# A change to a kernel

A Trainium2 kernel in raw Bass for eight cores. Each change is traced through the code before it is run; then its result is given, and at the end why.

## The inputs

From the reference program:

~~~python
kernel_name = 'mk_seq_preln_d1_jaxref_2048_0d474c'
def setup_inputs(seed: int = 0):
    np.random.seed(seed)
    _w = jnp.asarray
    def _L0_attn_setup():
        import jax, jax.numpy as jnp
        import numpy as np
        HID = 2048
        EXPAND = 2
        INTER = EXPAND * HID
        NH = 64
        HD = 64
        NG = 8
        SS = 128
        CK = 4
        CH = 256
        EPS = 1e-06
        CONV_DIM = INTER + 2 * NG * SS
        PROJ = INTER + CONV_DIM + NH
        B_SZ, SEQ = (2, 2048)
        def segment_sum(x):
            T = x.shape[-1]
            x = jnp.repeat(x[..., None], T, axis=-1)
            x = jnp.where(jnp.tril(jnp.ones((T, T), dtype=bool), k=-1), x, 0.0)
            s = jnp.cumsum(x, axis=-2)
            return jnp.where(jnp.tril(jnp.ones((T, T), dtype=bool), k=0), s, -jnp.inf)
        key = jax.random.key(seed)
        ks = jax.random.split(key, 6)
        sc = 0.02
        return {'input_states': jax.random.normal(ks[0], (B_SZ, SEQ, HID), dtype=jnp.float32), 'in_proj_w': jax.random.normal(ks[1], (HID, PROJ), dtype=jnp.float32) * sc, 'conv_w': jax.random.normal(ks[2], (CK, 1, CONV_DIM), dtype=jnp.float32) * sc, 'conv_b': jnp.zeros((CONV_DIM,), dtype=jnp.float32), 'dt_bias': jnp.ones((NH,), dtype=jnp.float32), 'A_log': jnp.log(jnp.arange(1, NH + 1, dtype=jnp.float32)), 'D': jnp.ones((NH,), dtype=jnp.float32), 'norm_w': jnp.ones((INTER,), dtype=jnp.float32), 'out_proj_w': jax.random.normal(ks[3], (INTER, HID), dtype=jnp.float32) * sc}
    _L0_attn_in = _L0_attn_setup()
    def _L0_ffn_setup():
        import jax, jax.numpy as jnp
        import numpy as np
        D_MODEL = 2048
        D_EXPERT = 8192
        EPS = 1e-08
        def ternary_quant(w):
            scale = jnp.mean(jnp.abs(w)) + EPS
            q = jnp.clip(jnp.round(w / scale), -1.0, 1.0) * scale
            return w + jax.lax.stop_gradient(q - w)
        key = jax.random.key(seed)
        k_x, k_up, k_gate, k_down = jax.random.split(key, 4)
        std_in = 1.0 / np.sqrt(D_MODEL)
        std_exp = 1.0 / np.sqrt(D_EXPERT)
        return {'x': jax.random.normal(k_x, (4, 2048, D_MODEL), dtype=jnp.float32), 'W_up': jax.random.normal(k_up, (D_EXPERT, D_MODEL), dtype=jnp.float32) * std_in, 'W_gate': jax.random.normal(k_gate, (D_EXPERT, D_MODEL), dtype=jnp.float32) * std_in, 'W_down': jax.random.normal(k_down, (D_MODEL, D_EXPERT), dtype=jnp.float32) * std_exp}
    _L0_ffn_in = _L0_ffn_setup()
    _d = {
        "L0_attn_input_states": _L0_attn_in["input_states"],
        "L0_attn_in_proj_w": _L0_attn_in["in_proj_w"],
        "L0_attn_conv_w": _L0_attn_in["conv_w"],
        "L0_attn_conv_b": _L0_attn_in["conv_b"],
        "L0_attn_dt_bias": _L0_attn_in["dt_bias"],
        "L0_attn_A_log": _L0_attn_in["A_log"],
        "L0_attn_D": _L0_attn_in["D"],
        "L0_attn_norm_w": _L0_attn_in["norm_w"],
        "L0_attn_out_proj_w": _L0_attn_in["out_proj_w"],
        "L0_ffn_W_up": _L0_ffn_in["W_up"],
        "L0_ffn_W_gate": _L0_ffn_in["W_gate"],
        "L0_ffn_W_down": _L0_ffn_in["W_down"],
    }
    _x0 = _d["L0_attn_input_states"]
    _d["L0_attn_input_states"] = jax.random.normal(jax.random.fold_in(jax.random.key(seed), 1), (8, 2048, 2048), dtype=_x0.dtype)
    del _x0
    return _d
~~~

## The kernel

This version passes the check below. Parts that the changes do not touch are left out, as marked.

~~~python
import numpy as np
import ml_dtypes
import concourse.bass as bass
import concourse.mybir as mybir
from contextlib import ExitStack
from concourse.bass_utils import run_bass_kernel_spmd
F32 = mybir.dt.float32
BF16 = mybir.dt.bfloat16
AF = mybir.ActivationFunctionType
ALU = mybir.AluOpType
AX = mybir.AxisListType
T = 2048
DM = 2048
INTER = 4096
NH, HDIM, NG, SSZ = 64, 64, 8, 128
CONV_DIM = 6144
PROJ = 10304
# ... lines 18 to 23 left out
def make_consts():
# ... lines 25 to 34 left out
    st = np.zeros((128, 128), np.float32)
# ... lines 36 to 38 left out
class K:
# ... lines 40 to 42 left out
    def sb(self, name, cols, dt, rows=128):
# ... lines 44 to 46 left out
    def vb(self, kb, cols):
        o = int(kb * 512)
        return self.M[:, o:o + cols]
    def vf(self, kb, cols):
        return self.vb(kb, 2 * cols).bitcast(F32)
    def build(self):
        nc = self.nc
        inp = lambda n, s, d=F32: nc.dram_tensor(n, list(s), d, kind="ExternalInput").ap()
        scr = lambda n, s, d: nc.dram_tensor(n, list(s), d, kind="Internal").ap()
        self.x_in = inp("x", (T, DM))
        self.wps = inp("wps", (80, 128, 2048))
        self.wdt_in = inp("wdt", (128, 1024))
# ... lines 59 to 61 left out
        self.wd_in = inp("wd", (64, 128, 2048))
        self.M = self.sb("arena", 204 * 512, BF16)
        const_in = [
# ... lines 65 to 74 stand in the diff
        c, src = {}, {}
        for n, w, d, r, kb in const_in:
            if kb is None:
                c[n] = self.sb("c_" + n, w, d, r)[:, :]
            else:
                c[n] = self.vb(kb, w) if d == BF16 else self.vf(kb, w)
            if n not in src:
                src[n] = inp(n, (r, w), d)
            self.consts.append((c[n], src[n]))
        self.c = c
# ... lines 85 to 104 stand in the diff
        self.pt = [self.pb[6].bitcast(BF16), self.pb[7].bitcast(BF16)]
        self.s_phase = self.sem("phase_done")
        self.declare()
        with nc.Block() as blk:
            @blk.tensor
# ... lines 110 to 117 stand in the diff
                self.pe_ffn(e)
            @blk.vector
# ... lines 120 to 127 stand in the diff
                self.dve_ffn(e)
            @blk.scalar
            def _(e):
# ... lines 131 to 138 stand in the diff
                self.act_ffn(e)
            @blk.gpsimd
# ... lines 141 to 147 stand in the diff
                self.pool_ffn(e)
            @blk.sync
# ... lines 150 to 156 stand in the diff
                self.sp_out(e)
                self.sp_ffn(e)
        self.ctx.close()
        return nc
    def join(self, e):
        self.phase += 1
        e.drain().then_inc(self.s_phase, 1)
# ... lines 164 to 169 stand in the diff
        self.s_vl = s("vector_job_landed")
        self.s_vjob = s("vector_job_done")
        self.s_wow = s("wo_written")
        self.s_jd = [s(f"down_job_landed{i}") for i in range(4)]
        self.s_djob = s("down_job_done")
        self.s_red = s("sums_reduced")
# ... lines 176 to 184 stand in the diff
        self.s_lnevA = s("ln1_evicted_scalar")
        self.s_wdt = s("wdt_landed")
        self.s_dtV = s("dt_vector_step")
        self.s_dtA = s("dt_scalar_step")
        self.s_dtP = s("dt_matmul_done")
        self.s_tab = s("decay_tables_written")
# ... lines 191 to 200 left out
        self.s_dmm = s("decay_exponents_done")
        self.s_sm = [s("decay_rows_landed0"), s("decay_rows_landed1")]
# ... lines 203 to 242 left out
        self.s_ow = [s(f"out_written{i}") for i in range(4)]
        self.s_gram = s("y_squares_done")
# ... lines 245 to 322 stand in the diff
        return self.feats()[:, j, :]
    def feats(self):
        return self.vb(112, 9216).rearrange("p (j c) -> p j c", j=6)
    def gates(self):
        return self.vb(130, 6144).rearrange("p (j c) -> p j c", j=4)
# ... lines 328 to 330 left out
    def acc(self, v):
        return self.vf(148.25 + 2.0625 * (v % 2), 514)
    def at(self, kb, q, cols):
        w = cols * 2 / 1024
        return self.vb(kb + w * (q % 2), cols)
# ... lines 336 to 343 left out
    def mov(self, q):
        return self.at(169, q, 1024)
    def stat(self, q):
        return self.at(173, q, 128)
# ... lines 348 to 367 left out
    def hg(self, k, q):
        o = 384 * (q // 16 % 2) + 128 * k + q % 16 * 8
        return self.vf(193, 768)[:, o:o + 8]
# ... lines 371 to 374 left out
    def slabs_of(self, hf):
        return range(5 * hf, 5 * hf + 5)
    def steps_of(self, m, hf):
        return [(i, q) for i, q in enumerate(range(4 * m - 5 + 2 * hf, 4 * m - 3 + 2 * hf))
                if 0 <= q < 128]
    def pos(self, q):
        return q * 128 % 1536
# ... lines 382 to 394 stand in the diff
                     start=True, stop=True).then_inc(self.s_dtP, 1)
        for b in range(2):
# ... lines 397 to 403 stand in the diff
    def dve_dt(self, e):
# ... lines 405 to 410 stand in the diff
                        ).then_inc(self.s_dtV, 1)
        e.wait_ge(self.s_dtA, 3)
        e.scalar_tensor_tensor(self.t2, self.t1, 0.0, self.t2, ALU.max, ALU.add
                               ).then_inc(self.s_dtV, 1)
        e.wait_ge(self.s_dtV, 2)
        e.tensor_tensor(h16(self.t1), h16(self.t2),
# ... lines 417 to 424 stand in the diff
        e.wait_ge(self.s_dtV, 5)
# ... lines 426 to 438 stand in the diff
        e.wait_ge(self.s_dtP, 4)
# ... lines 440 to 447 stand in the diff
                e.wait_ge(self.s_spt, 1)
            else:
                e.wait_ge(self.s_dtA, 3 + k)
            e.dma_start(out=self.tab_s.transpose([2, 1, 0, 3])[k],
                        in_=self.tabs[k].rearrange("p (g c) -> p g c", g=8)).then_inc(self.s_tab, 16)
        for k in (3, 0, 1, 2):
            if k == 3:
                e.wait_ge(self.s_dtA, 7)
# ... lines 456 to 470 stand in the diff
                ahead = dict(self.steps_of(m, hf + 1))
# ... lines 472 to 477 stand in the diff
                        self.pe_x2(e, steps[0])
                    if 2 <= i < 4 and i - 2 in ahead:
# ... lines 480 to 482 left out
    def pe_slab(self, e, m, j):
# ... lines 484 to 491 left out
        for k in range(16):
            mm = e.matmul(self.pb[n % 3], w[:, k * 128:(k + 1) * 128],
                          self.xlnT()[:, k, tb * 512:(tb + 1) * 512],
                          start=(k == 0), stop=(k == 15))
        mm.then_inc(self.s_dn, 1)
    def tr_bank(self):
        return self.pb[3].bitcast(BF16)
    def scores(self):
        return self.pb[3][:, 320:448]
    def pe_x1(self, e, m, q):
# ... lines 502 to 505 left out
        for j in range(5):
            e.transpose(self.tr_bank()[:, j * 128:(j + 1) * 128], self.feat(j)[:, p:p + 128],
                        self.c["ident_b"])
# ... lines 509 to 514 stand in the diff
        for b in range(2):
            e.matmul(self.pb[4 + b].rearrange("p (h l) -> p h l", h=4), self.c["ident_b"],
                     self.c["mask_neg"].unsqueeze(1).broadcast_to([128, 4, 128]),
                     start=True, stop=False)
        for b in range(2):
            mm = e.matmul(self.pb[4 + b], self.stat(q), self.mov(q)[:, b * 512:(b + 1) * 512],
                          start=False, stop=True)
        mm.then_inc(self.s_dmm, 1)
    def pe_x2(self, e, q):
# ... lines 524 to 533 left out
        for h in range(8):
            y = self.pb[6][:, (h // 2) * 128:(h // 2 + 1) * 128]
            mm = e.matmul(y, self.hsdt(q)[:, h * 128:(h + 1) * 128],
                          self.Mbuf(q)[:, h * 128:(h + 1) * 128], start=False,
                          stop=(c == 0 and h == 7))
            if c:
                mm = e.matmul(y, self.Spad(q)[:, h * 128:(h + 1) * 128],
                              self.Chbuf(q)[:, h * 128:(h + 1) * 128], start=False,
                              stop=(h == 7))
        mm.then_inc(self.s_y, 1)
# ... lines 544 to 546 left out
        e.matmul(self.pb[7], self.btm(q), self.hsdec(q), start=True, stop=True
                 ).then_inc(self.s_x2, 1)
    def dve_fused(self, e):
        for i in range(2):
            e.memset(self.hsdt(i), 0.0)
# ... lines 552 to 557 stand in the diff
                steps = dict(self.steps_of(m, hf))
                v = 6 * m + 3 * hf
# ... lines 560 to 572 left out
                    self.dve_m(e, steps[1])
                if 0 in steps:
# ... lines 575 to 580 stand in the diff
                    self.dve_conv(e, v + 2)
                last = steps.get(1)
# ... lines 583 to 591 left out
    def dve_conv(self, e, v):
# ... lines 593 to 595 left out
        for i, k in enumerate((0, 2, 3)):
            if i:
                e.wait_ge(self.s_cv, 4 * v + i)
            e.scalar_tensor_tensor(a[:, lo:hi], x[:, lo + k:hi + k], self.cw(v, k), a[:, lo:hi],
                                   ALU.mult, ALU.add).then_inc(self.s_cv, 1)
# ... lines 601 to 604 left out
    def dve_tr(self, e, q):
# ... lines 606 to 611 left out
        e.tensor_tensor(self.hsdt_heads(q),
                        self.tr_bank()[:, 0:512].rearrange("p (a x d) -> p a x d", a=4, x=2),
                        self.hg(0, q).rearrange("p (a x) -> p a x", a=4).unsqueeze(3)
                        .broadcast_to([128, 4, 2, 64]), ALU.mult).then_inc(self.s_trd, 1)
    def dve_ch(self, e, q):
# ... lines 617 to 619 left out
        e.tensor_tensor(h8(self.Chbuf(q)), h8(self.eac(q)),
                        self.feat(5)[:, p:p + 128].unsqueeze(1).broadcast_to([128, 8, 128]),
                        ALU.mult).then_inc(self.s_ch, 1)
# ... lines 623 to 629 left out
    def dve_y(self, e, q):
# ... lines 631 to 635 left out
        e.tensor_tensor(self.yf(q).rearrange("p (j l) -> p j l", j=4),
                        self.pb[6].rearrange("p (j l) -> p j l", j=4),
                        self.gates()[:, :, p:p + 128], ALU.mult).then_inc(self.s_yev, 1)
# ... lines 639 to 641 left out
        if c:
            e.wait_ge(self.s_smul, q - q // 16 * 2)
            e.wait_ge(self.s_scast, self.n_upd(q - 1))
            e.tensor_add(self.S32(), self.Stmp(), self.pb[7]).then_inc(self.s_sadd, 1)
        else:
            if q:
                e.wait_ge(self.s_scast, self.n_upd(q - 1))
# ... lines 649 to 668 stand in the diff
                    self.act_silu(e, v)
                    self.act_evict(e, v + 1, n + 2)
                    self.load_job(e, job + 3)
                if 0 in ahead:
                    self.act_exp(e, ahead[0])
# ... lines 674 to 690 stand in the diff
        return self.vf((104, 196, 200)[i % 3], 1024)
    def job_out(self, i):
        return self.vb((104, 196, 200)[i % 3], 1024)
    def wo_half(self, dram, w):
        return dram[w // 2 * 128:w // 2 * 128 + 128, w % 2 * 1024:w % 2 * 1024 + 1024]
    def sum_col(self, t, half):
        o = 128 * (t % 2) + t // 2 * 2 + half
        return self.sums[:, o:o + 1]
    def load_job(self, e, i):
        n, k = divmod(i, 3)
        if n >= 64:
            return
        if k == 2 and n:
            e.wait_ge(self.s_wow, 16 * n)
        elif n:
            e.wait_ge(self.s_job, i - 2)
        src = self.wo_half(self.wo, n) if k == 2 else self.wtile(2 * n + k)[:, 0:1024]
        e.dma_start(out=self.job_buf(i), in_=src).then_inc(self.s_jl[k], 16)
    def act_job(self, e, i):
        n, k = divmod(i, 3)
        e.wait_ge(self.s_jl[k], 16 * (n + 1))
        if k < 2:
            e.activation(self.job_out(i), self.job_buf(i), AF.Abs,
                         accum_out=self.sum_col(2 * n + k, 0)).then_inc(self.s_job, 1)
        else:
            e.activation(self.job_out(i), self.job_buf(i), AF.Identity,
                         scale=self.c["nwcol"][:, n // 2:n // 2 + 1]).then_inc(self.s_job, 1)
    def store_wo(self, e, i):
        e.wait_ge(self.s_job, i + 1)
        e.dma_start(out=self.wo_half(self.wo_b, i // 3), in_=self.job_out(i)
                    ).then_inc(self.s_wow, 16)
    def dve_job(self, e, q):
        e.wait_ge(self.s_vl, 16 * (q + 1))
        e.tensor_reduce(self.sum_col(q, 1), self.vf(108, 1024), axis=AX.X, op=ALU.add,
                        apply_absolute_value=True).then_inc(self.s_vjob, 1)
    def load_dve_job(self, e, q):
        if q:
            e.wait_ge(self.s_vjob, q)
        e.dma_start(out=self.vf(108, 1024), in_=self.wtile(q)[:, 1024:2048]).then_inc(self.s_vl, 16)
    def act_evict(self, e, v, n):
# ... lines 731 to 735 left out
        e.activation(self.xc(v)[:, 3:515], self.pb[n % 3], AF.Copy).then_inc(self.s_rel, 1)
        e.wait_ge(self.s_rel, n + 1)
        e.activation(self.acc(v)[:, lo:hi], self.xc(v)[:, lo + 1:hi + 1], AF.Identity,
                     scale=self.cw(v, 1), bias=self.c["convb"][:, s:s + 1]).then_inc(self.s_tap, 1)
# ... lines 740 to 761 left out
    def act_exp(self, e, q):
        e.wait_ge(self.s_dmm, q + 2)
        if q >= 2:
            e.wait_ge(self.s_m, q - 1)
        e.activation(self.Ebuf(q), self.P[:, 2048:3072], AF.Exp).then_inc(self.s_exp, 1)
    def act_state(self, e, q):
# ... lines 768 to 770 left out
        e.activation(self.Spad(q + 1).rearrange("p (a x d) -> p a x d", a=4, x=4)[:, :, 0:4:3, :],
                     self.S32().rearrange("p (a x d) -> p a x d", a=4, x=2), AF.Copy
                     ).then_inc(self.s_scast, 1)
    def load_w(self, e, s):
# ... lines 775 to 786 stand in the diff
                    if i == 0:
                        self.pool_smult(e, q)
# ... lines 789 to 791 left out
                if m % 4 == 3 and m < 32:
                    for j in self.slabs_of(hf):
# ... lines 794 to 797 left out
    def pool_step(self, e, m, q):
# ... lines 799 to 802 left out
        e.tensor_tensor(self.dhs(q).rearrange("p (j l) -> p j l", j=4),
                        self.feats()[:, 0:4, p:p + 128],
                        self.c["dcol"][:, 4 * g:4 * g + 4].unsqueeze(2).broadcast_to([128, 4, 128]),
                        ALU.mult).then_inc(self.s_dh, 1)
        e.wait_ge(self.s_trd, 3 * q + 3)
        self.wait_tables(e, q)
        e.tensor_tensor(self.hsdec(q).rearrange("p (a x d) -> p a x d", a=4, x=2),
                        self.hsdt_heads(q),
                        self.hg(1, q).rearrange("p (a x) -> p a x", a=4).unsqueeze(3)
                        .broadcast_to([128, 4, 2, 64]), ALU.mult).then_inc(self.s_hdec, 1)
    def pool_smult(self, e, q):
# ... lines 814 to 818 left out
        e.tensor_tensor(self.Stmp().rearrange("p (h d) -> p h d", h=8),
                        self.S32().rearrange("p (h d) -> p h d", h=8),
                        self.hg(2, q).unsqueeze(2).broadcast_to([128, 8, 64]),
                        ALU.mult).then_inc(self.s_smul, 1)
    def sp_fused(self, e):
        self.load_tables(e, 0)
        for i in range(2):
            self.load_decays(e, i)
            self.load_eac(e, i)
        self.load_dve_job(e, 0)
        for q in range(2, 4):
            self.load_decays(e, q)
        for q in range(128):
            if q < 127:
                self.load_dve_job(e, q + 1)
# ... lines 834 to 846 left out
    def load_tables(self, e, g):
        e.dma_start(out=self.vf(193, 768)[:, 384 * (g % 2):384 * (g % 2) + 384],
                    in_=self.tab_s[g].rearrange("p k c -> p (k c)")).then_inc(self.s_tg[g % 2], 16)
    def load_decays(self, e, q):
# ... lines 851 to 868 stand in the diff
    def yn_buf(self, tt):
        return self.vb(176 + 8 * (tt % 2), 4096)
    def xr_buf(self, tt):
        return self.vf(160 + 8 * (tt % 2), 2048)
    def xl2(self):
        return self.vb(192, 2048)
    def xT(self):
        return self.vb(128, 16384).rearrange("p (t k c) -> p t k c", t=8, k=16)
# ... lines 877 to 890 left out
        for tt in range(16):
# ... lines 892 to 902 left out
    def pe_out_mm(self, e, u, k):
        tt, db = divmod(u, 4)
        y = self.yn_buf(tt)[:, k * 128:(k + 1) * 128]
        mm = e.matmul(self.pb[u % 5], y, self.wo_slab(k)[:, db * 512:(db + 1) * 512],
                      start=(k == 0), stop=(k == 31))
        if k == 31:
            mm.then_inc(self.s_omm, 1)
        if db == 0:
            mm = e.matmul(self.gram(tt), y, y, start=(k == 0 and tt != 1),
                          stop=(k == 31 and tt != 0))
            if k == 31:
                mm.then_inc(self.s_gram, 1)
# ... lines 915 to 939 left out
    def pe_ln2_transpose(self, e, tt, banks):
        e.wait_ge(self.s_oxl, tt + 1)
        for k in range(16):
            tr = e.transpose(banks[k // 8][:, (k % 8) * 128:(k % 8 + 1) * 128],
                             self.xl2()[:, k * 128:(k + 1) * 128], self.c["ident_b"])
            if k % 8 == 7:
                tr.then_inc(self.s_otr, 1)
    def dve_out(self, e):
        st = self.st2
# ... lines 949 to 951 left out
        for tt in range(16):
# ... lines 953 to 956 left out
            e.scalar_tensor_tensor(self.gram(tt), self.gram(tt), 1.0, self.c["ident_b"], ALU.mult,
                                   ALU.mult, accum_out=st[:, 36:37]).then_inc(self.s_gex, 1)
            e.wait_ge(self.s_xr[tt % 2], 16 * (tt // 2 + 1))
            e.wait_ge(self.s_rms, 2 * tt + 2)
            for db in range(4):
# ... lines 962 to 967 left out
                e.scalar_tensor_tensor(xb[:, db * 512:(db + 1) * 512], self.pb[u % 5],
                                       st[:, 38:39], xb[:, db * 512:(db + 1) * 512],
                                       ALU.mult, ALU.add).then_inc(self.s_oadd, 1)
# ... lines 971 to 974 left out
            e.bn_aggr(st[:, 32:34], st[:, 0:24]).then_inc(self.s_ost, 1)
# ... lines 976 to 978 left out
            e.tensor_scalar(self.xl2(), xb, st[:, 32:33], st[:, 34:35],
                            ALU.subtract, ALU.mult).then_inc(self.s_oxl, 1)
# ... lines 981 to 990 left out
    def act_ln2_evict(self, e, tt, banks):
        e.wait_ge(self.s_otr, 2 * tt + 2)
        self.wait_x2_free(e, tt)
        e.activation(self.x2_dst(tt)[:, 8:16, :], banks[1].rearrange("p (k c) -> p k c", c=128),
                     AF.Copy).then_inc(self.s_oevA, 1)
    def act_scales(self, e, lo, hi, bank):
        c = self.c_scal
        e.wait_ge(self.s_sum, lo // 2 + 1)
        e.activation(c[:, lo:hi], bank[:, 0:hi - lo], AF.Identity, scale=1.0 / (DE * DM),
                     bias=self.c["eps128"][:, 0:1]).then_inc(self.s_scl, 1)
# ... lines 1001 to 1003 left out
        if lo == 0:
            e.activation(c[:, 7:8], c[:, 0:1], AF.Copy, scale=-1.0).then_inc(self.s_scal, 1)
# ... lines 1006 to 1008 left out
    def act_out(self, e):
# ... lines 1010 to 1012 left out
        st = self.st2
        self.act_scales(e, 0, 2, self.pb[6])
        for tt in range(16):
            e.wait_ge(self.s_gex, tt + 1)
            e.activation(st[:, 37:38], st[:, 36:37], AF.Ln, scale=1.0 / INTER,
                         bias=self.c["eps128"][:, 2:3]).then_inc(self.s_rms, 1)
# ... lines 1019 to 1021 left out
            e.activation(st[:, 38:39], st[:, 37:38], AF.Exp, scale=-0.5).then_inc(self.s_rms, 1)
# ... lines 1023 to 1038 left out
            e.activation(st[:, 34:35], st[:, 35:36], AF.Exp, scale=-0.5).then_inc(self.s_rstd, 1)
# ... lines 1040 to 1043 left out
        for tt in range(16):
# ... lines 1045 to 1064 left out
    def wait_used(self, e, u):
        half, n = divmod(u, 96)
        m = n - 64
        if m >= 0 and m % 8 == 7:
            e.wait_ge(self.s_dmm2, 32 * half + (m // 8 + 1) * 8)
        else:
            e.wait_ge(self.s_wused, 92 * half + n + 1 - max(m, 0) // 8)
# ... lines 1072 to 1083 left out
    def quantise(self, e, t):
# ... lines 1085 to 1097 left out
        e.scalar_tensor_tensor(self.ring(t), w, self.c_scal[:, 10 + mi:11 + mi], self.ring(t),
                               ALU.is_lt, ALU.subtract).then_inc(self.s_q, 1)
# ... lines 1100 to 1108 left out
    def wait_tiles(self, e, half, t):
# ... lines 1110 to 1113 left out
    def pe_unit0(self, e):
# ... lines 1115 to 1118 left out
        for blk in range(2):
# ... lines 1120 to 1124 left out
            for part in range(2):
                self.wait_tiles(e, 0, part)
                for k in range(16):
                    mm = e.matmul(self.pb[4 + 2 * part + blk],
# ... lines 1129 to 1131 left out
                if blk and part == 0:
                    mm.then_inc(self.s_umm, 1)
        mm.then_inc(self.s_wused, 1)
    def pe_ffn(self, e):
        for half in range(2):
            for n in range(64):
# ... lines 1138 to 1152 left out
                for part in range(2):
# ... lines 1154 to 1156 left out
                    self.wait_tiles(e, half, t)
                    for k in range(16):
                        for blk in range(2):
                            mm = e.matmul(self.pb[b + 2 * part + blk],
# ... lines 1161 to 1163 left out
                    if part == 0:
                        mm.then_inc(self.s_umm, 1)
                mm.then_inc(self.s_wused, 1)
            for m in range(32):
                db, g8 = divmod(m, 8)
                for i in range(2):
                    self.wait_tiles(e, half, 128 + 2 * m + i)
                for j in range(8):
# ... lines 1172 to 1175 left out
                    elif g8 == 0 and j % 4 == 0:
                        e.wait_ge(self.s_h, 64 * half + 63 + j // 4)
                    for es in range(8):
                        mm = e.matmul(self.pb[tt], self.h(8 * g8 + es)[:, tt * 128:(tt + 1) * 128],
                                      self.ring(2 * m + es // 4)[:, (es % 4) * 512:(es % 4 + 1) * 512],
                                      start=(g8 == 0 and es == 0), stop=(g8 == 7 and es == 7))
                    if g8 == 7:
                        mm.then_inc(self.s_dmm2, 1)
                if g8 < 7:
                    mm.then_inc(self.s_wused, 1)
    def dve_ffn(self, e):
        for half in range(2):
            for n in range(64):
# ... lines 1189 to 1192 left out
                e.wait_ge(self.s_usil, 64 * half + n + 1)
                self.wait_used(e, 96 * half + n)
                e.tensor_mul(self.h(n), self.h(n), self.P[:, (b + 2) * 512:(b + 4) * 512]
                             ).then_inc(self.s_h, 1)
            for m in range(32):
# ... lines 1198 to 1201 left out
                if g8 == 7:
                    for j in range(8):
# ... lines 1204 to 1206 left out
                        e.scalar_tensor_tensor(self.x1_piece(v), self.pb[(j + 4) % 8],
                                               self.c_scal[:, 6:7], self.x1_piece(v),
                                               ALU.mult, ALU.add).then_inc(self.s_dnev, 1)
    def out_piece(self, dram, v):
        half, db, j = v // 32, v // 8 % 4, v % 8
# ... lines 1212 to 1232 left out
    def act_ffn(self, e):
        for half in range(2):
            for n in range(64):
                b = self.up_banks(n)
                e.wait_ge(self.s_umm, 64 * half + n + 1)
                e.activation(self.h(n), self.P[:, b * 512:(b + 2) * 512], AF.Silu,
                             scale=self.c_scal[:, 7:8]).then_inc(self.s_usil, 1)
# ... lines 1240 to 1271 left out
def prep_base(L0_attn_in_proj_w, L0_attn_conv_w, L0_attn_conv_b, L0_attn_dt_bias,
# ... lines 1273 to 1280 left out
    wdt = np.asarray(L0_attn_in_proj_w, np.float32)[:, PROJ - NH:].reshape(16, 128, NH)
# ... lines 1282 to 1307 left out
~~~

## The check

Each version is built for the chip and then run in the instruction-level simulator with its race detector on. The run must end, and the outputs must be finite and agree with the reference within bounds. A version can fail by a data race, a semaphore race, a deadlock, NaN or inf, wrong values, a read of memory that it has not written, or a refusal by the build. The simulator fills memory that was never written with NaN and refuses most reads of bytes that still belong to an earlier tile.

## Change 1, to the kernel above

~~~diff
--- before.py
+++ after.py
@@ -65,10 +65,10 @@
             ("ident_b", 128, BF16, 128, None), ("eps128", 4, F32, 128, None),
             ("ones_f", 128, F32, 128, None),
             ("convw", NSLAB * 4, F32, 128, None), ("convb", NSLAB, F32, 128, None),
-            ("mask_neg", 128, BF16, 128, None), ("dtb128", NH, F32, 128, 145.25),
+            ("mask_neg", 128, BF16, 128, None), ("dtb128", NH, F32, 128, 174.5),
             ("dcol", 32, F32, 128, None), ("nwcol", 32, F32, 128, None),
-            ("cums_pos", 128, F32, 128, 144), ("rev_strict", 128, F32, 128, 144.5),
-            ("alog128", NH, F32, 128, 145.5),
+            ("cums_pos", 128, F32, 128, 173.5), ("rev_strict", 128, F32, 128, 174),
+            ("alog128", NH, F32, 128, 152.75),
             ("minus_rows", 128, BF16, 128, 173), ("minus_rows", 128, BF16, 128, 173.25),
             ("head_ind", 1024, BF16, 128, 169), ("head_ind", 1024, BF16, 128, 171)]
         self.consts = []
@@ -85,20 +85,20 @@
         self.out = nc.dram_tensor("out", [T, DM], F32, kind="ExternalOutput").ap()
         self.tern_s = scr("tern_s", (192, 128, 2048), BF16)
         self.wo_b = scr("wo_b", (INTER, DM), BF16)
-        self.dec_s = scr("dec_s", (8, 2, 8, 3, 8, 128), BF16)
-        self.eac_s = scr("eac_s", (8, 2, 8, 8, 128), BF16)
+        self.dec_s = scr("dec_s", (8, 2, 3, 64, 128), BF16)
+        self.eac_s = scr("eac_s", (8, 2, 64, 128), BF16)
         self.tab_s = scr("tab_s", (8, 128, 3, 128), F32)
         self.ynT_s = scr("ynT_s", (16, 128, 32, 128), BF16)
         self.x1_s = scr("x1_s", (T, DM), F32)
         self.x2T_s = scr("x2T_s", (128, 8, 16, 128), BF16)
-        self.c_expa = self.vf(145.75, NH)
+        self.c_expa = self.vf(152.5, NH)
         self.sums = self.sb("abs_sums", 256, F32)
         self.c_scal = self.sb("c_scal", 16, F32)
         self.st2 = self.sb("ln_stats", 80, F32)
         self.t1, self.t2 = self.vf(153, 1024), self.vf(157, 1024)
         self.wdt = self.vb(161, 1024)
         self.r1 = self.vf(165, 1024)
-        self.tabs = [self.vf(o, 1024) for o in (196, 200, 161)]
+        self.tabs = [self.vf(o, 1024) for o in (192, 108, 161)]
         self.split = [self.vb(o, 1024) for o in (181, 183, 189, 191)]
         self.P = self.ctx.enter_context(nc.psum_tensor("pb", [128, 4096], F32))
         self.pb = [self.P[:, i * 512:(i + 1) * 512] for i in range(8)]
@@ -110,8 +110,6 @@
             def _(e):
                 self.phase = 0
                 self.pe_ln1(e)
-                self.join(e)
-                self.pe_dt(e)
                 self.pe_fused(e)
                 self.join(e)
                 self.pe_out(e)
@@ -120,8 +118,6 @@
             def _(e):
                 self.phase = 0
                 self.dve_ln1(e)
-                self.join(e)
-                self.dve_dt(e)
                 self.dve_fused(e)
                 self.join(e)
                 self.dve_out(e)
@@ -131,8 +127,6 @@
                 self.phase = 0
                 self.act_consts(e)
                 self.act_ln1(e)
-                self.join(e)
-                self.act_dt(e)
                 self.act_fused(e)
                 self.join(e)
                 self.act_out(e)
@@ -141,7 +135,6 @@
             def _(e):
                 self.phase = 0
                 self.pool_ln1(e)
-                self.join(e)
                 self.pool_fused(e)
                 self.join(e)
                 self.pool_out(e)
@@ -150,7 +143,6 @@
             def _(e):
                 self.phase = 0
                 self.sp_ln1(e)
-                self.join(e)
                 self.sp_dt(e)
                 self.sp_fused(e)
                 self.join(e)
@@ -164,6 +156,7 @@
         e.wait_ge(self.s_phase, 5 * self.phase)
     def declare(self):
         s = self.sem
+        self.s_first = s("first_const_landed")
         self.s_const = s("const_landed")
         self.s_jl = [s(f"job_landed{i}") for i in range(3)]
         self.s_job = s("job_done")
@@ -176,9 +169,10 @@
         self.s_sum = s("sums_broadcast")
         self.s_scl = s("mean_done")
         self.s_scal = s("scales_ready")
-        self.s_x = [s(f"x_landed{i}") for i in range(3)]
+        self.s_x = [s(f"x_landed{i}") for i in range(4)]
         self.s_lnst = s("ln1_stat_step")
         self.s_lnrs = s("ln1_rstd_step")
+        self.s_lnb = s("ln1_bias_done")
         self.s_lnx = s("ln1_normed")
         self.s_lntr = s("ln1_transposed")
         self.s_lnevV = s("ln1_evicted_vector")
@@ -245,78 +239,105 @@
         self.s_gex = s("y_squares_taken")
         self.s_rms = s("rms_step")
     def act_consts(self, e):
-        for dst, src in self.consts:
+        for dst, src in self.consts[:2]:
+            e.dma_start(out=dst, in_=src).then_inc(self.s_first, 16)
+        e.wait_ge(self.s_first, 32)
+    def pool_consts(self, e):
+        for dst, src in self.consts[2:]:
             e.dma_start(out=dst, in_=src).then_inc(self.s_const, 16)
-        e.wait_ge(self.s_const, 16 * len(self.consts))
-        e.activation(self.c_expa[:, :], self.c["alog128"], AF.Exp)
+    def wait_consts(self, e):
+        e.wait_ge(self.s_const, 16 * (len(self.consts) - 2))
     def wtile(self, t):
         if t >= 128:
             return self.wd_in[t - 128]
         return (self.wg_in if t % 2 else self.wu_in)[t // 2]
     def x_buf(self, tt):
-        return self.vf(112 + 8 * (tt % 3), 2048)
+        return self.vf(112 + 8 * (tt % 4), 2048)
     def xl1(self, tt):
-        return self.vb(136 + 4 * (tt % 2), 2048)
+        return self.vb((181, 192)[tt % 2], 2048)
+    def st1(self, tt):
+        return self.vf(189 + 0.25 * (tt % 4), 64)
     def xlnT(self):
         return self.vb(0, 32768).rearrange("p (k c) -> p k c", k=16)
     def ln1_bank(self, tt, half):
-        return self.pb[4 + 2 * (tt % 2) + half].bitcast(BF16)
+        return self.pb[2 * (tt % 2) + half].bitcast(BF16)
     def sp_ln1(self, e):
         for tt in range(16):
-            if tt >= 3:
-                e.wait_ge(self.s_lnx, tt - 2)
+            if tt >= 4:
+                e.wait_ge(self.s_lnx, tt - 3)
             e.dma_start(out=self.x_buf(tt), in_=self.x_in[tt * 128:(tt + 1) * 128, :]
-                        ).then_inc(self.s_x[tt % 3], 16)
+                        ).then_inc(self.s_x[tt % 4], 16)
     def dve_ln1(self, e):
-        for tt in range(17):
+        for tt in range(18):
             if tt < 16:
-                st = self.st2[:, 40 * (tt % 2):40 * (tt % 2) + 40]
+                st = self.st1(tt)
                 xs = self.x_buf(tt)
-                e.wait_ge(self.s_x[tt % 3], 16 * (tt // 3 + 1))
+                e.wait_ge(self.s_x[tt % 4], 16 * (tt // 4 + 1))
                 for b in range(4):
                     e.bn_stats(st[:, 6 * b:6 * b + 6], xs[:, b * 512:(b + 1) * 512]
                                ).then_inc(self.s_lnst, 1)
                 e.wait_ge(self.s_lnst, 5 * tt + 4)
                 e.bn_aggr(st[:, 32:34], st[:, 0:24]).then_inc(self.s_lnst, 1)
-            if tt:
-                self.dve_ln1_evict(e, tt - 1)
-            if tt < 16:
-                e.wait_ge(self.s_lnrs, 2 * tt + 2)
-                if tt >= 2:
-                    e.wait_ge(self.s_lntr, 2 * tt - 2)
-                e.tensor_scalar(self.xl1(tt), xs, st[:, 32:33], st[:, 34:35],
-                                ALU.subtract, ALU.mult).then_inc(self.s_lnx, 1)
+            if 0 < tt < 17:
+                st = self.st1(tt - 1)
+                e.wait_ge(self.s_lnrs, 2 * tt)
+                e.tensor_scalar(st[:, 36:37], st[:, 32:33], st[:, 34:35], -1.0, ALU.mult, ALU.mult
+                                ).then_inc(self.s_lnb, 1)
+            if tt > 1:
+                self.dve_ln1_evict(e, tt - 2)
     def dve_ln1_evict(self, e, tt):
         e.wait_ge(self.s_lntr, 2 * tt + 1)
         e.tensor_copy(self.xlnT()[:, 0:8, tt * 128:(tt + 1) * 128],
                       self.ln1_bank(tt, 0).rearrange("p (k c) -> p k c", c=128)
                       ).then_inc(self.s_lnevV, 1)
     def act_ln1(self, e):
-        for tt in range(17):
+        for tt in range(18):
             if tt < 16:
-                st = self.st2[:, 40 * (tt % 2):40 * (tt % 2) + 40]
+                st = self.st1(tt)
                 e.wait_ge(self.s_lnst, 5 * tt + 5)
                 e.activation(st[:, 35:36], st[:, 33:34], AF.Ln, bias=self.c["eps128"][:, 1:2]
                              ).then_inc(self.s_lnrs, 1)
                 e.wait_ge(self.s_lnrs, 2 * tt + 1)
                 e.activation(st[:, 34:35], st[:, 35:36], AF.Exp, scale=-0.5
                              ).then_inc(self.s_lnrs, 1)
-            if tt:
-                e.wait_ge(self.s_lntr, 2 * tt)
-                e.activation(self.xlnT()[:, 8:16, (tt - 1) * 128:tt * 128],
-                             self.ln1_bank(tt - 1, 1).rearrange("p (k c) -> p k c", c=128), AF.Copy
+            if 0 < tt < 17:
+                st = self.st1(tt - 1)
+                e.wait_ge(self.s_lnb, tt)
+                if tt > 2:
+                    e.wait_ge(self.s_lntr, 2 * tt - 4)
+                e.activation(self.xl1(tt - 1), self.x_buf(tt - 1), AF.Identity, scale=st[:, 34:35],
+                             bias=st[:, 36:37]).then_inc(self.s_lnx, 1)
+            if tt > 1:
+                e.wait_ge(self.s_lntr, 2 * tt - 2)
+                e.activation(self.xlnT()[:, 8:16, (tt - 2) * 128:(tt - 1) * 128],
+                             self.ln1_bank(tt - 2, 1).rearrange("p (k c) -> p k c", c=128), AF.Copy
                              ).then_inc(self.s_lnevA, 1)
     def pe_ln1(self, e):
-        for tt in range(16):
-            e.wait_ge(self.s_lnx, tt + 1)
-            if tt >= 2:
-                e.wait_ge(self.s_lnevV, tt - 1)
-                e.wait_ge(self.s_lnevA, tt - 1)
-            for k in range(16):
-                tr = e.transpose(self.ln1_bank(tt, k // 8)[:, (k % 8) * 128:(k % 8 + 1) * 128],
-                                 self.xl1(tt)[:, k * 128:(k + 1) * 128], self.c["ident_b"])
-                if k % 8 == 7:
-                    tr.then_inc(self.s_lntr, 1)
+        e.wait_ge(self.s_first, 32)
+        for tt in range(17):
+            if tt < 16:
+                e.wait_ge(self.s_lnx, tt + 1)
+                if tt >= 2:
+                    e.wait_ge(self.s_lnevV, tt - 1)
+                    e.wait_ge(self.s_lnevA, tt - 1)
+                for k in range(16):
+                    tr = e.transpose(self.ln1_bank(tt, k // 8)[:, (k % 8) * 128:(k % 8 + 1) * 128],
+                                     self.xl1(tt)[:, k * 128:(k + 1) * 128], self.c["ident_b"])
+                    if k % 8 == 7:
+                        tr.then_inc(self.s_lntr, 1)
+            if tt == 1:
+                e.wait_ge(self.s_wdt, 16)
+            if tt:
+                self.pe_dt_raw(e, tt - 1)
+    def pe_dt_raw(self, e, tt):
+        e.wait_ge(self.s_lnevV, tt + 1)
+        e.wait_ge(self.s_lnevA, tt + 1)
+        for k in range(16):
+            mm = e.matmul(self.pb[6 + tt // 8][:, (tt % 8) * 64:(tt % 8 + 1) * 64],
+                          self.xlnT()[:, k, tt * 128:(tt + 1) * 128],
+                          self.wdt[:, k * 64:(k + 1) * 64], start=(k == 0), stop=(k == 15))
+        if tt == 15:
+            mm.then_inc(self.s_dmm, 1)
     def w_slot(self, s):
         return self.vb(64 + 4 * (s % NW), 2048)
     def feat(self, j):
@@ -382,13 +403,6 @@
     def n_upd(self, q):
         return 15 * (q // 16) + min(q % 16, 14) + 1
     def pe_dt(self, e):
-        e.wait_ge(self.s_wdt, 16)
-        for tt in range(16):
-            for k in range(16):
-                mm = e.matmul(self.pb[6 + tt // 8][:, (tt % 8) * 64:(tt % 8 + 1) * 64],
-                              self.xlnT()[:, k, tt * 128:(tt + 1) * 128],
-                              self.wdt[:, k * 64:(k + 1) * 64], start=(k == 0), stop=(k == 15))
-        mm.then_inc(self.s_dmm, 1)
         e.wait_ge(self.s_dtV, 3)
         for b in range(2):
             e.matmul(self.pb[4 + b], self.c["rev_strict"], self.t1[:, b * 512:(b + 1) * 512],
@@ -397,7 +411,9 @@
             e.matmul(self.pb[6 + b], self.c["ones_f"], self.t1[:, b * 512:(b + 1) * 512],
                      start=True, stop=True).then_inc(self.s_dtP, 1)
         for b in range(8):
-            mm = e.matmul(self.pb[b // 4][:, (b % 4) * 128:(b % 4 + 1) * 128],
+            if b == 4:
+                e.wait_ge(self.s_dtA, 4)
+            mm = e.matmul(self.pb[3 + b // 4][:, (b % 4) * 128:(b % 4 + 1) * 128],
                           self.t1[:, b * 128:(b + 1) * 128], self.c["cums_pos"],
                           start=True, stop=True)
         mm.then_inc(self.s_dtP, 1)
@@ -405,6 +421,7 @@
         sp = self.tabs[0]
         h16 = lambda t: t.rearrange("p (c h) -> p c h", c=16)
         h168 = lambda t: t.rearrange("p (c g h) -> p c g h", c=16, g=8)
+        self.wait_consts(e)
         e.wait_ge(self.s_dmm, 1)
         e.tensor_tensor(h16(self.t1), h16(self.P[:, 3072:4096]),
                         self.c["dtb128"].unsqueeze(1).broadcast_to([128, 16, 64]), ALU.add
@@ -417,8 +434,9 @@
                         self.c_expa[:, :].unsqueeze(1).broadcast_to([128, 16, 64]), ALU.mult
                         ).then_inc(self.s_dtV, 1)
         e.tensor_copy(self.by_group(sp), h168(self.t2)).then_inc(self.s_spt, 1)
+    def dve_dt_split(self, e):
         e.wait_ge(self.s_dtA, 7)
-        e.tensor_tensor(self.r1, self.P[:, 0:1024], self.split[0], ALU.subtract
+        e.tensor_tensor(self.r1, self.P[:, 1536:2560], self.split[0], ALU.subtract
                         ).then_inc(self.s_dtV, 1)
         e.wait_ge(self.s_dtV, 4)
         e.tensor_copy(self.split[1], self.r1).then_inc(self.s_dtV, 1)
@@ -426,13 +444,16 @@
         e.tensor_tensor(self.split[2], self.r1, self.split[1], ALU.subtract
                         ).then_inc(self.s_dtV, 1)
     def act_dt(self, e):
-        h168 = lambda t: t.rearrange("p (c g h) -> p c g h", c=16, g=8)
+        self.wait_consts(e)
+        e.activation(self.c_expa[:, :], self.c["alog128"], AF.Exp)
         e.wait_ge(self.s_dtV, 1)
         e.activation(self.t2, self.t1, AF.Abs).then_inc(self.s_dtA, 1)
         e.wait_ge(self.s_dtA, 1)
         e.activation(self.t2, self.t2, AF.Exp, scale=-1.0).then_inc(self.s_dtA, 1)
         e.wait_ge(self.s_dtA, 2)
         e.activation(self.t2, self.t2, AF.Ln, bias=self.c["eps128"][:, 3:4]).then_inc(self.s_dtA, 1)
+    def act_dt_tables(self, e):
+        h168 = lambda t: t.rearrange("p (c g h) -> p c g h", c=16, g=8)
         e.wait_ge(self.s_dtP, 2)
         e.activation(self.by_group(self.tabs[1]), h168(self.P[:, 2048:3072]), AF.Exp, scale=-1.0
                      ).then_inc(self.s_dtA, 1)
@@ -440,8 +461,8 @@
         e.activation(self.by_group(self.tabs[2]), h168(self.P[:, 3072:4096]), AF.Exp, scale=-1.0
                      ).then_inc(self.s_dtA, 1)
         e.wait_ge(self.s_dtP, 5)
-        e.activation(self.split[3], self.P[:, 0:1024], AF.Exp, scale=-1.0).then_inc(self.s_dtA, 1)
-        e.activation(self.split[0], self.P[:, 0:1024], AF.Copy).then_inc(self.s_dtA, 1)
+        e.activation(self.split[3], self.P[:, 1536:2560], AF.Exp, scale=-1.0).then_inc(self.s_dtA, 1)
+        e.activation(self.split[0], self.P[:, 1536:2560], AF.Copy).then_inc(self.s_dtA, 1)
     def sp_dt(self, e):
         for k in range(3):
             if k == 0:
@@ -456,15 +477,11 @@
             elif k:
                 e.wait_ge(self.s_dtV, 4 + k)
             for cp in range(2):
-                for g in range(8):
-                    r = cp * 64 + g * 8
-                    src = self.split[k][r:r + 8, :].rearrange("h (c l) -> h c l", c=8)
-                    dst = self.eac_s[:, cp, g] if k == 3 else self.dec_s[:, cp, g, k]
-                    e.dma_start(out=dst.transpose([1, 0, 2]), in_=src).then_inc(self.s_tab, 16)
-        e.wait_ge(self.s_tab, 16 * 67)
+                src = self.split[k][cp * 64:cp * 64 + 64, :].rearrange("h (c l) -> h c l", c=8)
+                dst = self.eac_s[:, cp] if k == 3 else self.dec_s[:, cp, k]
+                e.dma_start(out=dst.transpose([1, 0, 2]), in_=src).then_inc(self.s_tab, 16)
+        e.wait_ge(self.s_tab, 16 * 11)
     def pe_fused(self, e):
-        e.wait_ge(self.s_dtA, 7)
-        e.wait_ge(self.s_dtV, 4)
         for m in range(34):
             for hf in range(2):
                 steps = dict(self.steps_of(m, hf))
@@ -472,6 +489,8 @@
                 for i, j in enumerate(self.slabs_of(hf)):
                     if m < 32:
                         self.pe_slab(e, m, j)
+                    if m + hf == 0 and i == 2:
+                        self.pe_dt(e)
                     if i < 2 and i in steps:
                         self.pe_x1(e, m, steps[i])
                     if i == 2 and 0 in steps:
@@ -509,6 +528,9 @@
         e.matmul(self.scores(), self.feat(4)[:, p:p + 128], self.feat(5)[:, p:p + 128],
                  start=True, stop=True).then_inc(self.s_x1, 1)
     def pe_decay(self, e, q):
+        if q == 0:
+            e.wait_ge(self.s_dtA, 7)
+            e.wait_ge(self.s_dtV, 4)
         e.wait_ge(self.s_sm[q % 2], 32 * (q // 2 + 1))
         if q:
             e.wait_ge(self.s_exp, q)
@@ -552,6 +574,7 @@
             e.memset(self.Spad(i), 0.0).then_inc(self.s_clr, 1)
         for v in range(6):
             e.memset(self.xc(v), 0.0).then_inc(self.s_clr, 1)
+        self.dve_dt(e)
         last = None
         for m in range(34):
             for hf in range(2):
@@ -575,6 +598,8 @@
                     self.dve_y(e, steps[0])
                 if m < 32:
                     self.dve_conv(e, v + 1)
+                    if v == 0:
+                        self.dve_dt_split(e)
                 if 1 in steps:
                     self.dve_job(e, steps[1])
                 if m < 32:
@@ -649,20 +674,19 @@
             e.tensor_copy(self.S32(), self.pb[7]).then_inc(self.s_sadd, 1)
     def act_fused(self, e):
         e.wait_ge(self.s_clr, 8)
-        e.wait_ge(self.s_tab, 16 * 67)
-        for i in range(3):
-            self.load_job(e, i)
+        self.act_dt(e)
         last = None
         for m in range(34):
             for hf in range(2):
                 steps, ahead = dict(self.steps_of(m, hf)), dict(self.steps_of(m, hf + 1))
-                v, n, job = 6 * m + 3 * hf, 10 * m + 5 * hf, 3 * (2 * m + hf)
+                v, n, job = 6 * m + 3 * hf, 10 * m + 5 * hf, 3 * (2 * m + hf) - 3
                 if m < 32:
                     self.act_evict(e, v, n)
                 if last is not None:
                     self.act_state(e, last)
                 if m < 32:
-                    self.act_job(e, job)
+                    if job >= 0:
+                        self.act_job(e, job)
                     self.act_gate(e, n + 1)
                     if 0 < job:
                         self.load_job(e, job + 2)
@@ -674,17 +698,28 @@
                 if 0 in steps:
                     self.act_state(e, steps[0])
                 if m < 32:
-                    self.act_job(e, job + 1)
+                    if job >= 0:
+                        self.act_job(e, job + 1)
+                    else:
+                        self.act_dt_tables(e)
                     self.act_evict(e, v + 2, n + 3)
                     self.load_job(e, job + 4)
                 if 1 in ahead:
                     self.act_exp(e, ahead[1])
                 if m < 32:
-                    self.act_job(e, job + 2)
+                    if job >= 0:
+                        self.act_job(e, job + 2)
                     self.act_gate(e, n + 4)
-                    self.store_wo(e, job + 2)
+                    if job >= 0:
+                        self.store_wo(e, job + 2)
+                    else:
+                        self.load_job(e, 2)
                     self.act_silu(e, v + 1)
                     self.act_silu(e, v + 2)
+                elif m == 32 and hf == 0:
+                    for i in range(3):
+                        self.act_job(e, job + i)
+                    self.store_wo(e, job + 2)
                 last = steps.get(1)
         e.wait_ge(self.s_wow, 16 * 64)
     def job_buf(self, i):
@@ -775,12 +810,13 @@
         e.dma_start(out=self.w_slot(s), in_=self.wps[s]).then_inc(self.s_wl[s % NW], 16)
     def pool_ln1(self, e):
         e.dma_start(out=self.wdt, in_=self.wdt_in).then_inc(self.s_wdt, 16)
+        self.pool_consts(e)
         for s in range(NW):
             if s in (0, 3):
                 e.wait_ge(self.s_lnx, 8 + 5 * (s // 3))
             self.load_w(e, s)
     def pool_fused(self, e):
-        e.wait_ge(self.s_tab, 16 * 67)
+        e.wait_ge(self.s_tab, 16 * 11)
         for m in range(34):
             for hf in range(2):
                 for i, q in self.steps_of(m, hf):
@@ -851,18 +887,16 @@
         g, c = divmod(q, 16)
         if q >= 2:
             e.wait_ge(self.s_dmm, q)
-        e.dma_start(out=self.stat(q)[0:24, :],
-                    in_=self.dec_s[c // 2, c % 2, g].rearrange("k h l -> (k h) l")
-                    ).then_inc(self.s_sm[q % 2], 16)
-        e.dma_start(out=self.mov(q)[24:27, :],
-                    in_=self.dec_s[c // 2, c % 2, g].rearrange("k h l -> k (h l)")
+        rows = self.dec_s[c // 2, c % 2][:, 8 * g:8 * g + 8, :]
+        e.dma_start(out=self.stat(q)[0:24, :], in_=rows).then_inc(self.s_sm[q % 2], 16)
+        e.dma_start(out=self.mov(q)[24:27, :], in_=rows.rearrange("k h l -> k (h l)")
                     ).then_inc(self.s_sm[q % 2], 16)
     def load_eac(self, e, q):
         g, c = divmod(q, 16)
         if q >= 2:
             e.wait_ge(self.s_ch, q - 1)
         e.dma_start(out=self.eac(q),
-                    in_=self.eac_s[c // 2, c % 2, g].rearrange("h l -> (h l)").unsqueeze(0)
+                    in_=self.eac_s[c // 2, c % 2, 8 * g:8 * g + 8].rearrange("h l -> (h l)").unsqueeze(0)
                     .broadcast_to([128, 1024])).then_inc(self.s_eac[q % 2], 16)
     def wo_slab(self, k):
         return self.vb(4 * k, 2048)
~~~

### Trace

1. Hunks in order.
 - Consts: dtb128, cums_pos, rev_strict, alog128 move to arena KiB 174.5, 173.5, 174, 152.75.
 - dec_s and eac_s reshaped; c_expa to 152.5; tabs to 192, 108, 161.
 - All five engines lose the join between ln1 and dt; PE, DVE and ACT also lose the dt call there.
 - New semaphores s_first, s_lnb; s_x has four entries.
 - Constants split between ACT (first two) and Pool (rest).
 - ln1: four x buffers, xl1 at 181/192, st1 at 189, banks 0..3, normalisation on ACT, raw dt matmuls interleaved into banks 6,7.
 - pe_dt after slab i=2, exponents in banks 3,4.
 - dve_dt/dve_dt_split and act_dt/act_dt_tables split up.
 - sp_dt stores per cp; 11 DMAs.
 - pe_decay gets the dtA/dtV waits.
 - ACT jobs lag by one round (`job = 3 * (2 * m + hf) - 3`), with a tail at m=32.
 - load_decays/load_eac sliced anew.

2. Joins: every engine loses exactly one, so `5 * self.phase` still matches. The s_tab total is 3 tables + 4·2 = 11, matching `16 * 11`.

3. ln1 semaphores. At tt=5 SP waits `s_lnx` ≥ 2, so the normalisation of tile 1 has read x_buf(1) before it is refilled. At tt=3 ACT writes xl1(2) over xl1(0) after `s_lntr` ≥ 2, which are both halves of tile 0. At tt=17 the evict of tile 15 waits s_lntr 31 (DVE) and 32 (ACT). The bias wait `s_lnb` ≥ tt follows s_lnrs 2·tt. DVE rewrites st1 slot tt%4 only after x(tt) landed, hence after lnx tt-3. Closed.

4. ln1 banks: PE at tt waits s_lnevV and s_lnevA ≥ tt-1 before reusing bank pair tt%2. pe_dt_raw(15) waits both at 16, so slabs in banks 0..2 and the exponents in bank 3 start after the last evicts. Closed.

5. Could x_buf (112..144) still be read when dve_fused clears buffers without the join? DVE has then passed s_lntr 31; those transposes waited s_lnx 16, so all x reads are over. The homes of hsdt, Spad and Ebuf are on omitted lines, so overlap with xl1 is not judged.

6. Constants: ident_b and eps128 are waited for by ACT and PE through s_first. The rest are waited for by ACT and DVE in `wait_consts`. PE's first use of rev_strict follows `s_dtV` ≥ 3, which comes after DVE's wait. c_expa is written on ACT without an increment; DVE reads it after s_dtA 3, a later instruction on that queue. The Trainium skill's ScalarE queue is strict FIFO (the TensorE page), which supports but does not by itself prove completion; the finding does not rest on it.

7. Early progress, m=0 hf=0. PE: slabs 0,1,2, then pe_dt, needing s_dtV 3 and, at b=4, s_dtA 4. ACT before act_dt_tables: evict of n=0, gate n=1, silu 0, evict of n=2. All need only slabs 0..2 and conv(0). ACT then makes s_dtA 4 after s_dtP 2. DVE's dve_dt_split comes after conv(1), whose evict is already issued. No cycle here. Banks 4,5 hold rev_strict sums; the b=4 wait protects bank 4 until ACT read it.

8. pe_decay(0): steps_of(0,2) = range(-1,1), so q=0 runs at m=0 hf=1, i=3; it waits s_dtA 7 and s_dtV 4 before writing banks 4,5. pe_x1(0) in bank 3 is later still. Closed.

9. Arena after the move. `self.tabs = [self.vf(o, 1024) for o in (192, 108, 161)]`: vf of 1024 fp32 is 4096 bytes, so tabs[0] is KiB 192..196. `self.split = [self.vb(o, 1024) for o in (181, 183, 189, 191)]`: 2048 bytes each, so split[3] is 191..193. KiB 192..193 belongs to both, on all 128 partitions. With tabs[0] at 196 they were disjoint.

10. Is the read of tabs[0] finished before split[3] is written? Writer of tabs[0]: `e.tensor_copy(self.by_group(sp), ...).then_inc(self.s_spt, 1)`. Reader: SP's DMA for k=0 after s_spt 1, completion on s_tab. Writer of split[3]: ACT, `e.wait_ge(self.s_dtP, 5)` then `e.activation(self.split[3], ..., AF.Exp, ...)`. ACT's old s_tab wait is removed, and no s_tab wait precedes this activation in the printed lines.
 Indirect paths: s_dtP 5 comes from PE, which waited s_dtV 3 and s_dtA 4. s_dtV 3 precedes even the copy into tabs[0]. s_dtA 4 is ACT's own. Pool waits s_tab at 11 DMAs, which include those reading split[3], so it comes afterwards. SP's own s_tab wait is likewise last. SP issuing k=1 after k=0 shows nothing about the completion of k=0: the Trainium skill's DMA page gives only the full semaphore count as proof of landing.
 So the DMA read of KiB 192..193 and ACT's write there are unordered. An earlier DVE copy is ordered by way of conv(0) and silu, at best; the DMA is not.

11. The other tables. tabs[1] at 108..112 meets only load_dve_job, after s_tab 11. tabs[2] at 161 covers wdt, whose last read precedes s_dmm 1. load_job(0) fills 104..108 and load_job(1) fills 196..200, clear of the tables. Closed.

12. Job counts. A round J loads J+3 and J+4 and, if J>0, J+2. J=-3 loads 0, 1 and, in the else branch, 2. J=0 loads 3, 4; J=3 loads 5, 6, 7. The last round with m<32 is m=31 hf=1, J=186: it loads 188, 189, 190. At m=32 hf=0, J=189, the new branch runs act_job(189), (190), (191) and loads nothing. Job 191 is n=63, k=2: `e.wait_ge(self.s_jl[k], 16 * (n + 1))` needs 1024, while loads of k=2 are n=0..62, 1008. In the earlier kernel J=189 ran inside m<32 and issued `load_job(e, job + 2)` = 191. ACT stops for ever at the end of the phase. Only an unseen load could help, and none is printed.

13. load_decays: `out=self.stat(q)[0:24, :]` with rows (3, 8, 128) has equal element counts, 3072, in the same order, but unequal ranks. Whether the builder takes that is not shown. The row slice itself addresses head 8g+h correctly.

14. Weighing. Two faults stand. The unordered overlap of tabs[0] and split[3] is met in the first half-round, m=0 hf=0, and missing ordering there holds on every schedule even when the DMA happens to finish early. The never-loaded job 191 is a certain hang, but it comes at m=32, after almost the whole fused phase. With a race detector on, the forecast is that the data race is reported first; a hang would follow if it were not flagged.

Verdict before the run: it fails with a data race (chance of passing: 3 in 100).

### Result

The version failed with a data race.

~~~text
RaceCondition: Single-core race (core 0)
WRITE(arena) without proper synchronization with prior op READ(arena) that updates decay_tables_written to 16, but this WRITE only waited on decay_tables_written >= 0. The prior op is SDMA packets on HWDGE queue of SP (qSPDynamicHW) engines 0,1,2,3,4,5,6,7,8,9,10,11,12,13,14,15 (#16 on engine 0).
Prior Instruction I-39955 :  SP DMACopy out=[dt.float32@tab_s_set:[[384, 128], [49152, 8], [1, 128]]] in=[dt.float32@arena_set+49152:[[52224, 128], [128, 8], [1, 128]]] queue=qSPDynamicHW mode=Copy oob_is_err=True cce_op=AluOpType.bypass single_packet=False ant_dge_precooked=True  update:S[decay_tables_written]+=16
Current Instruction I-33489 : ACT Activation out=[dt.bfloat16@arena_set+97792:[[104448, 128], [1, 1024]]] in=[dt.float32@pb_set+1536:[[4096, 128], [1, 1024]], 0, -1, 0] func=ActivationFunctionType.Exp  update:S[dt_scalar_step]++1
~~~

## Trying a fix

Steps 9 and 10: I-39955 reads tabs[0] from KiB 192 (49152 fp32), I-33489 writes split[3] from KiB 191 (97792 bf16). ACT needs `s_tab` at 48, all three table stores, whose waits stop at `s_dtA` 5. Step 12's missing load of job 191 is restored too.

~~~diff
--- before.py
+++ after.py
@@ -462,4 +462,5 @@
                      ).then_inc(self.s_dtA, 1)
         e.wait_ge(self.s_dtP, 5)
+        e.wait_ge(self.s_tab, 16 * 3)
         e.activation(self.split[3], self.P[:, 1536:2560], AF.Exp, scale=-1.0).then_inc(self.s_dtA, 1)
         e.activation(self.split[0], self.P[:, 1536:2560], AF.Copy).then_inc(self.s_dtA, 1)
@@ -718,4 +719,5 @@
                     self.act_silu(e, v + 2)
                 elif m == 32 and hf == 0:
+                    self.load_job(e, job + 2)
                     for i in range(3):
                         self.act_job(e, job + i)
~~~

The remaining eight stores of `sp_dt` wait for `s_dtA` 7, so 48 counts exactly the table stores and makes no cycle with ACT. Job 191 waits for `s_wow` 1008, reached by 63 issued stores, then brings `s_jl[2]` to 1024. The main risk is another overlap in the homes of fused buffers on left-out lines, now used without the join; the printed counts otherwise close. Chance of passing: 80 in 100.

The patched version passed the check.

The run confirms that the wait at 48 closes the reported race and that the patched kernel ends; it was not run on a chip. The patch cures the fault while keeping the new addresses. ACT also waits for the second and third table stores, which the shared count requires. A separate semaphore for the first store, or disjoint bytes, would avoid that. The job 191 hunk was not tested alone.

## Why change 1 failed

The deciding rule, from the Trainium skill's DMA page, is that only the full semaphore count shows that a DMA has finished. Before the change the table at KiB 196 to 200 shared no bytes with the exponentials; the wait that ACT lost came after `act_dt` and never ordered this write. A chip could therefore store exponentials in place of table values (not run).

The trace in hindsight. Steps 9 and 10 decided it: the byte ranges, then the missing `s_tab` order. Step 11 says `tabs[1]` at 108 to 112 "meets only load_dve_job"; `wo_slab(27)` is 4·27 = KiB 108 to 112 as well, in the later out phase behind a join, so harmless. Step 10's ordering of the DVE copy "by way of conv(0) and silu, at best" is a guess on left-out lines, and step 8 assumes the left-out call of `pe_decay`. Step 13's doubt is settled: the failing and the patched version both built with that slice. Step 12's count holds: 63 loads give 1008 against 1024, a hang not run. The patched version lacks it, since `self.load_job(e, job + 2)` loads 189 + 2 = 191.

To carry over. When a scratch table moves in a hand-laid arena, convert every neighbour to byte ranges and, for each overlap, find what orders the last access to the old bytes before the new writer. Where that access is a DMA, look for a wait on its full semaphore count, made by the writer or passed on to it through another engine. When a software pipeline is shifted by a round, count loads against waits for its last item.
